# Natural tile order for the first DMA-transposed pair, half-tile handshakes between normalisation and transpose, and a shorter GpSimd statistics chain

A Trainium2 kernel in raw Bass for eight cores, reviewed for correctness before it was run.

## The reference

~~~python
import numpy as np
import jax
import jax.numpy as jnp
def _softmax(x, axis=-1):
    return jax.nn.softmax(x, axis=axis)
def _gelu(x):
    return jax.nn.gelu(x, approximate=True)
def _silu(x):
    return jax.nn.silu(x)
def _sigmoid(x):
    return jax.nn.sigmoid(x)
def _layernorm(x, axis=-1, eps=1e-5):
    m = jnp.mean(x, axis=axis, keepdims=True)
    v = jnp.var(x, axis=axis, keepdims=True)
    return (x - m) / jnp.sqrt(v + eps)
def _scatter_add(tgt, idx, src, axis=0):
    return tgt.at[idx].add(src)
def _segment_sum(src, seg, n):
    return jax.ops.segment_sum(src, seg, n)
kernel_name = 'mk_prb_d1_jaxref_2048_1448e3'
def setup_inputs(seed: int = 0):
    np.random.seed(seed)
    _w = jnp.asarray
    def _L0_attn_setup():
        import jax, jax.numpy as jnp
        import numpy as np
        B, T, D, S = (8, 4096, 2048, 64)
        key = jax.random.key(seed)
        ks = jax.random.split(key, 7)
        sd_in = 1.0 / np.sqrt(D)
        sd_s = 1.0 / np.sqrt(S)
        x = jax.random.normal(ks[0], (B, T, D), jnp.float32)
        Wa = jax.random.uniform(ks[1], (S, D), jnp.float32, -sd_in, sd_in)
        ba = jax.random.uniform(ks[2], (S,), jnp.float32, -sd_in, sd_in)
        Wb = jax.random.uniform(ks[3], (S, D), jnp.float32, -sd_in, sd_in)
        bb = jax.random.uniform(ks[4], (S,), jnp.float32, -sd_in, sd_in)
        Wout = jax.random.uniform(ks[5], (D, S), jnp.float32, -sd_s, sd_s)
        bout = jax.random.uniform(ks[6], (D,), jnp.float32, -sd_s, sd_s)
        return {'x': x, 'Wa': Wa, 'ba': ba, 'Wb': Wb, 'bb': bb, 'Wout': Wout, 'bout': bout}
    _L0_attn_in = _L0_attn_setup()
    def _L0_ffn_setup():
        import jax, jax.numpy as jnp
        import numpy as np
        B, S, D_IN, D_OUT = (4, 2048, 2048, 2048)
        EPS = 1e-10
        key = jax.random.key(seed)
        kx, kw, kb = jax.random.split(key, 3)
        x = jax.random.normal(kx, (B, S, D_IN), dtype=jnp.float32)
        weight = jax.random.normal(kw, (D_OUT, D_IN), dtype=jnp.float32) * 0.02
        bias = jax.random.normal(kb, (D_OUT,), dtype=jnp.float32) * 0.02
        return {'x': x, 'weight': weight, 'bias': bias}
    _L0_ffn_in = _L0_ffn_setup()
    _d = {
        "L0_attn_x": _L0_attn_in["x"],
        "L0_attn_Wa": _L0_attn_in["Wa"],
        "L0_attn_ba": _L0_attn_in["ba"],
        "L0_attn_Wb": _L0_attn_in["Wb"],
        "L0_attn_bb": _L0_attn_in["bb"],
        "L0_attn_Wout": _L0_attn_in["Wout"],
        "L0_attn_bout": _L0_attn_in["bout"],
        "L0_ffn_weight": _L0_ffn_in["weight"],
        "L0_ffn_bias": _L0_ffn_in["bias"],
    }
    _x0 = _d["L0_attn_x"]
    _d["L0_attn_x"] = jax.random.normal(jax.random.fold_in(jax.random.key(seed), 1), (8, 4096, 2048), dtype=_x0.dtype)
    del _x0
    return _d
def reference(L0_attn_x, L0_attn_Wa, L0_attn_ba, L0_attn_Wb, L0_attn_bb, L0_attn_Wout, L0_attn_bout, L0_ffn_weight, L0_ffn_bias):
    def _L0_attn_ref(x, Wa, ba, Wb, bb, Wout, bout):
        import jax, jax.numpy as jnp
        import numpy as np
        B, T, D, S = (8, 4096, 2048, 64)
        a = jnp.tanh(jnp.einsum('btd,sd->bts', x, Wa) + ba)
        b = jnp.tanh(jnp.einsum('btd,sd->bts', x, Wb) + bb)
        def step(h, ab):
            at, bt = ab
            h = at * h + bt
            return (h, h)
        h0 = jnp.zeros((x.shape[0], Wa.shape[0]), x.dtype)
        _, hs = jax.lax.scan(step, h0, (jnp.swapaxes(a, 0, 1), jnp.swapaxes(b, 0, 1)))
        hs = jnp.swapaxes(hs, 0, 1)
        return x + jnp.einsum('bts,ds->btd', hs, Wout) + bout
    def _L0_ffn_ref(x, weight, bias):
        import jax, jax.numpy as jnp
        import numpy as np
        B, S, D_IN, D_OUT = (4, 2048, 2048, 2048)
        EPS = 1e-10
        scale = jnp.mean(jnp.abs(weight))
        w_t = jnp.clip(jnp.round(weight / (scale + EPS)), -1.0, 1.0)
        w_ste = weight + jax.lax.stop_gradient(w_t * scale - weight)
        return jnp.einsum('bsi,oi->bso', x, w_ste) + bias
    x = L0_attn_x
    xn = _layernorm(x, axis=-1)
    x = x + _L0_attn_ref(xn, L0_attn_Wa, L0_attn_ba, L0_attn_Wb, L0_attn_bb, L0_attn_Wout, L0_attn_bout) + _L0_ffn_ref(xn, L0_ffn_weight, L0_ffn_bias)
    return x
~~~

## The kernel before

This version passed the check below.

~~~python
import numpy as np
from contextlib import ExitStack
import concourse.bass as bass
import concourse.mybir as mybir
from concourse.bass_utils import run_bass_kernel_spmd
F32 = mybir.dt.float32
BF16 = mybir.dt.bfloat16
F16 = mybir.dt.float16
I32 = mybir.dt.int32
I16 = mybir.dt.int16
AF = mybir.ActivationFunctionType
OP = mybir.AluOpType
AX = mybir.AxisListType
T, D, S = 4096, 2048, 64
TT = 128
NT = T // TT
NCH = D // 128
NQ = 4
QW = D // NQ
NBANK = 6
NP = NT // 2
HD = D // 2
HC = NCH // 2
NSX = 6
MAGIC = 0x5F3759DF
INV_WN = 1.0 / (D * D)
EPS_W = 1e-10
EPS_LN = 1e-5
ABS_ACT = [c for c in range(NCH - 1) if c % 2 == 0]
ABS_DVE = [c for c in range(NCH - 1) if c % 2 == 1]
N_AA = len(ABS_ACT) + 2
N_AD = len(ABS_DVE) + 2
RND_DVE = [0, 4, 8, 12, 15]
RND_ACT = [c for c in range(NCH) if c not in RND_DVE]
PLAIN = ([(1, 2)] + [(0, q) for q in range(NQ)] + [(1, 0), (1, 1), (1, 3)]
         + [(2, q) for q in range(NQ)] + [(3, 2), (3, 3), (3, 0), (3, 1)])
NPL = len(PLAIN)
NFIRST = 7
PBANK = [6] + [i % NBANK for i in range(NPL - 1)]
SLOTS = [("X", "A11", "B11", None, 0, 0), ("Z", "A12", "B21", "ha0", 0, 0),
         ("X", "S2", "T2", None, 1, 0), ("Y", "S3", "T3", None, 1, 1),
         ("X", "S1", "T1", "hb1", 1, 1), ("Y", "A22", "T4", "hb0", 1, 0),
         ("X", "S4", "B22", "hd", 0, 1)]
NSL = 2 * len(SLOTS)
def unit_no(p, k):
    return NPL + NSL * (p - 2) + k + 1
def last_use(t):
    if t < 4:
        return 1 + max(i for i, (tt, _) in enumerate(PLAIN) if tt == t)
    return unit_no(t // 2, 3 if t % 2 == 0 else 11)
ORD = list(range(6)) + [t for n in range(3, NP) for t in (2 * n + 1, 2 * n)]
POS = {t: i for i, t in enumerate(ORD)}
TURNED = 6
def build():
    nc = bass.Bass("TRN2", target_bir_lowering=False)
    x_d = nc.dram_tensor("x", [T, D], F32, kind="ExternalInput").ap()
    wt_d = nc.dram_tensor("wt", [D, D], F32, kind="ExternalInput").ap()
    wab_d = nc.dram_tensor("wab", [128, NCH * 128], F32, kind="ExternalInput").ap()
    bab_d = nc.dram_tensor("bab", [128, 1], F32, kind="ExternalInput").ap()
    wo_d = nc.dram_tensor("wo", [S, D], F32, kind="ExternalInput").ap()
    bo_d = nc.dram_tensor("bo", [1, D], F32, kind="ExternalInput").ap()
    bi_d = nc.dram_tensor("bi", [1, D], F32, kind="ExternalInput").ap()
    idn_d = nc.dram_tensor("idn", [128, 128], F16, kind="ExternalInput").ap()
    y_d = nc.dram_tensor("y", [T, D], F32, kind="ExternalOutput").ap()
    with ExitStack() as est:
        e = est.enter_context
        def sb(name, shape, dt):
            return e(nc.sbuf_tensor(name, shape, dt))
        def sem(name):
            return e(nc.semaphore(name))
        wbuf = sb("wbuf", [128, NCH * D], F32)
        wab = sb("wab_s", [128, NCH * 128], BF16)
        wocv = sb("wocv", [65, D], BF16)
        sx = sb("sx", [128, NSX * D], F32)
        xnT = sb("xnT", [128, 4 * D], F16)
        hA = sb("hA", [65, 4 * TT], BF16)
        hD = sb("hD", [128, 2 * TT], BF16)
        sa = sb("sa", [64, 2 * TT], F32)
        sb0 = sb("sb0", [64, 2 * TT], F32)
        hs = sb("hs", [64, 2 * TT], F32)
        h_in = sb("h_in", [64, 1], F32)
        bab = sb("bab_s", [128, 1], F32)
        sidn = sb("sidn", [128, 128], F16)
        ones = sb("ones", [128, 128], F32)
        acc = sb("acc", [128, N_AA + N_AD], F32)
        tot = sb("tot", [128, 1], F32)
        scl = sb("scl", [128, 1], F32)
        inv = sb("inv", [128, 1], F32)
        ninv = sb("ninv", [128, 1], F32)
        bst = sb("bst", [128, 2 * 24], F32)
        mv = sb("mv", [128, 4 * 2], F32)
        msq = sb("msq", [128, 2], F32)
        uu = sb("uu", [128, 2], F32)
        yr = sb("yr", [128, 4], F32)
        p1r = sb("p1r", [128, 4], F32)
        nmr = sb("nmr", [128, 4], F32)
        magic = sb("magic", [128, 2], I32)
        two_i = sb("two_i", [128, 2], I32)
        shi = sb("shi", [128, 2], I32)
        pu = e(nc.psum_tensor("pu", [128, NBANK * QW], F32))
        pt = e(nc.psum_tensor("pt", [128, QW], F32))
        pab = e(nc.psum_tensor("pab", [128, 512], F32))
        s_x = [sem(f"s_x{i}") for i in range(NSX)]
        s_st = [sem(f"s_st{i}") for i in range(NSX)]
        s_w = [sem(f"s_w{c}") for c in range(NCH)]
        s_wl = sem("s_wl")
        s_idn = sem("s_idn")
        s_bab = sem("s_bab")
        s_bo = sem("s_bo")
        s_bi = sem("s_bi")
        s_wabl = sem("s_wabl")
        s_wol = sem("s_wol")
        s_wo2 = sem("s_wo2")
        s_brow = sem("s_brow")
        s_ms = sem("s_ms")
        s_aa = sem("s_aa")
        s_ad = sem("s_ad")
        s_sum = sem("s_sum")
        s_inv = sem("s_inv")
        s_hrow = sem("s_hrow")
        s_rnd = sem("s_rnd")
        s_rnv = sem("s_rnv")
        s_tern = sem("s_tern")
        s_T = sem("s_T")
        s_S = sem("s_S")
        s_mv = sem("s_mv")
        s_stats = sem("s_stats")
        s_xnb = sem("s_xnb")
        s_tr = sem("s_tr")
        s_xnT = sem("s_xnT")
        s_dt = sem("s_dt")
        s_ab = sem("s_ab")
        s_tanh = sem("s_tanh")
        s_scan = sem("s_scan")
        s_hsb = sem("s_hsb")
        s_unit = sem("s_unit")
        s_ev = sem("s_ev")
        s_v = sem("s_v")
        block = e(nc.Block())
        ptr = pt[:, :].bitcast(F16)
        def wslot(c):
            return wbuf[:, c * D:(c + 1) * D]
        wh = wbuf[:, :].bitcast(F16)
        def wpart(c, lo, hi):
            return wh[:, 2 * D * c + lo:2 * D * c + hi]
        def wpair(c, lo, hi):
            return wh[:, 2 * D * c:2 * D * (c + 2)].rearrange(
                "p (c w) -> p c w", c=2)[:, :, lo:hi]
        wint = xnT[:, 3 * D:4 * D].bitcast(I16)
        wo2 = wpart(5, HD, D).bitcast(BF16)
        xnb = wpair(6, HD, D)
        def xs(t, lo=0, hi=D):
            return sx[:, (t % NSX) * D + lo:(t % NSX) * D + hi]
        def xT(t, lo=0, hi=D):
            return xnT[:, (t % 4) * D + lo:(t % 4) * D + hi]
        def bank(b):
            if b == NBANK:
                return pt[:, :]
            return pu[:, b * QW:(b + 1) * QW]
        def sfac(n, i):
            c = {1: 0, 2: 1, 3: 2, 4: 3 + n % 2}[i]
            return wpart(c, HD, D)
        def left(p, name, c):
            if name == "A11":
                return xT(2 * p, 128 * c, 128 * (c + 1))
            if name == "A12":
                return xT(2 * p, HD + 128 * c, HD + 128 * (c + 1))
            if name == "A22":
                return xT(2 * p + 1, HD + 128 * c, HD + 128 * (c + 1))
            return sfac(p, int(name[1]))[:, 128 * c:128 * (c + 1)]
        def right(name, c, h):
            slot, lo = {"B11": (0, 0), "B21": (HC, 0), "B22": (HC, HD),
                        "T1": (0, D), "T2": (0, D + HD),
                        "T3": (HC, D), "T4": (HC, D + HD)}[name]
            return wpart(slot + c, lo + h * QW, lo + (h + 1) * QW)
        def slot_bank(p, k):
            x0, z0 = (0, 4) if p % 2 == 0 else (4, 0)
            return {"X": x0, "Y": 2, "Z": z0}[SLOTS[k // 2][0]] + k % 2
        def target(p, k):
            _, _, _, _, tile, half = SLOTS[k // 2]
            return 2 * p + tile, half * HD + (k % 2) * QW
        @block.sync
        def _(sync):
            def load(t):
                if t >= NSX:
                    sync.wait_ge(s_st[t % NSX], 32 * (t // NSX))
                sync.dma_start(out=xs(t), in_=x_d[TT * t:TT * (t + 1), :]
                               ).then_inc(s_x[t % NSX], 16)
            def store(t, lo, hi, evicted, inc=16):
                sync.wait_ge(s_ev, evicted)
                sync.dma_start(out=y_d[TT * t:TT * (t + 1), lo:hi], in_=xs(t, lo, hi)
                               ).then_inc(s_st[t % NSX], 16)
            def turn(t):
                sync.wait_ge(s_xnb, POS[t] + 1)
                sync.wait_ge(s_unit, last_use(t - 4))
                for half in range(2):
                    sync.dma_start_transpose(
                        out=xT(t, half * HD, (half + 1) * HD).rearrange(
                            "p (c w) -> p c w", c=HC),
                        in_=xnb[:, half, :]).then_inc(s_dt, 16)
            load(0)
            load(1)
            for c in range(NCH - 1):
                sync.dma_start(out=wslot(c),
                               in_=wt_d[128 * c:128 * (c + 1), :]
                               ).then_inc(s_w[c], 16)
            c = NCH - 1
            sync.dma_start(out=wbuf[:, c * D:c * D + HD],
                           in_=wt_d[128 * c:128 * (c + 1), 0:HD]).then_inc(s_w[c], 16)
            sync.dma_start(out=wbuf[:, c * D + HD:(c + 1) * D],
                           in_=wt_d[128 * c:128 * (c + 1), HD:D]).then_inc(s_wl, 16)
            load(2)
            load(3)
            sync.wait_ge(s_brow, 1)
            load(4)
            load(5)
            for t in range(4):
                store(t, 0, HD, last_use(t))
                store(t, HD, D, last_use(t))
                if t == 1:
                    load(7)
                    load(6)
            turn(7)
            for p in range(2, NP):
                n, m = p + 1, p + 2
                a, b = 2 * p, 2 * p + 1
                if m < NP:
                    load(2 * m + 1)
                if n < NP:
                    turn(2 * n)
                if m < NP:
                    load(2 * m)
                store(a, 0, HD, unit_no(p, 3))
                store(b, HD, D, unit_no(p, 9))
                if m < NP:
                    turn(2 * m + 1)
                store(b, 0, HD, unit_no(p, 11))
                if p + 1 < NP:
                    store(a, HD, D, unit_no(p, 13))
                else:
                    store(a, HD, HD + QW, unit_no(p, 12))
                    store(a, HD + QW, D, unit_no(p, 13))
            for i in range(NSX):
                tiles = len(range(i, NT, NSX))
                more = 16 if i == (NT - 2) % NSX else 0
                sync.wait_ge(s_st[i], 32 * tiles + more)
        @block.scalar
        def _(scalar):
            scalar.dma_start(out=sidn[:, :], in_=idn_d[:, :]).then_inc(s_idn, 16)
            scalar.dma_start(out=bab[:, :], in_=bab_d[:, :]).then_inc(s_bab, 16)
            scalar.dma_start(out=xs(4)[64:65, :], in_=bo_d[:, :]).then_inc(s_bo, 16)
            scalar.dma_start(out=xs(5)[64:65, :], in_=bi_d[:, :]).then_inc(s_bi, 16)
            def norm(t):
                scalar.wait_ge(s_stats, POS[t] + 1 if t >= TURNED or t in (2, 3) else
                               t // 2 * 2 + 2)
                if t == 3:
                    scalar.wait_ge(s_tern, NCH + 1)
                elif 4 <= t < TURNED:
                    scalar.wait_ge(s_unit, last_use(t - 4))
                i = t % 4
                if t < TURNED:
                    scalar.activation(xT(t), xs(t), AF.Identity, bias=nmr[:, i:i + 1],
                                      scale=yr[:, i:i + 1]).then_inc(s_xnb, 1)
                    return
                if POS[t] == TURNED:
                    scalar.wait_ge(s_T, 8)
                    scalar.wait_ge(s_unit, 14)
                else:
                    scalar.wait_ge(s_dt, 32 * (POS[t] - TURNED))
                two = xs(t).rearrange("p (h w) -> p h w", h=2)
                scalar.activation(xnb, two, AF.Identity, bias=nmr[:, i:i + 1],
                                  scale=yr[:, i:i + 1]).then_inc(s_xnb, 1)
            def resid(t):
                scalar.wait_ge(s_xnb, POS[t] + 1)
                i = t % 4
                scalar.activation(xs(t), xs(t), AF.Identity, bias=nmr[:, i:i + 1],
                                  scale=p1r[:, i:i + 1]).then_inc(s_v, 1)
            def evict_T(t, half):
                scalar.wait_ge(s_tr, 2 * POS[t] + half + 1)
                scalar.copy(xT(t, half * HD, (half + 1) * HD), ptr
                            ).then_inc(s_xnT, 1)
            def gates(n):
                scalar.wait_ge(s_ab, n + 1)
                if n >= 1:
                    scalar.wait_ge(s_scan, n)
                scalar.activation(sa[:, :], pab[0:64, 0:2 * TT], AF.Tanh,
                                  bias=bab[0:64, :])
                scalar.activation(sb0[:, :], pab[64:128, 0:2 * TT], AF.Tanh,
                                  bias=bab[64:128, :]).then_inc(s_tanh, 1)
            def states(n):
                scalar.wait_ge(s_scan, n + 1)
                if n >= 2:
                    scalar.wait_ge(s_unit, 8 * (n - 1) if n < 4 else
                                   unit_no(n - 2, NSL - 1))
                i = n % 2
                if n >= 2:
                    scalar.activation(hD[0:64, i * TT:(i + 1) * TT], hs[:, 0:TT],
                                      AF.Identity, bias=0.0, scale=inv[0:64, :])
                    scalar.activation(hD[64:128, i * TT:(i + 1) * TT], hs[:, TT:2 * TT],
                                      AF.Identity, bias=0.0, scale=ninv[0:64, :])
                scalar.activation(hA[0:64, 2 * i * TT:2 * (i + 1) * TT], hs[:, :],
                                  AF.Identity, bias=0.0, scale=inv[0:64, :]
                                  ).then_inc(s_hsb, 1)
            def absum(c, i, lo, hi):
                scalar.wait_ge(s_w[c], 16)
                if hi > HD and lo > 0:
                    scalar.wait_ge(s_wl, 16)
                if i >= 1:
                    scalar.wait_ge(s_aa, i)
                scalar.activation(pu[:, 0:hi - lo],
                                  wbuf[:, c * D + lo:c * D + hi], AF.Abs,
                                  accum_out=acc[:, i:i + 1]).then_inc(s_aa, 1)
            absum(0, 0, 0, D)
            norm(0)
            norm(1)
            absum(2, 1, 0, D)
            evict_T(0, 0)
            evict_T(0, 1)
            evict_T(1, 0)
            evict_T(1, 1)
            for i, c in enumerate(ABS_ACT):
                if i >= 2:
                    absum(c, i, 0, D)
                if i == 3:
                    resid(0)
                    resid(1)
            absum(NCH - 1, N_AA - 2, 0, QW)
            absum(NCH - 1, N_AA - 1, HD, HD + QW)
            scalar.wait_ge(s_inv, 1)
            scalar.wait_ge(s_bab, 16)
            for i, c in enumerate(RND_ACT):
                scalar.activation(wslot(c).bitcast(I16)[:, 0:D], wslot(c), AF.Identity,
                                  bias=0.0, scale=inv[:, :]).then_inc(s_rnd, 1)
                if i == 7:
                    gates(0)
            states(0)
            for n in range(1, NP):
                a, b = 2 * n, 2 * n + 1
                if n < TURNED // 2:
                    norm(a)
                    evict_T(a, 0)
                    norm(b)
                    evict_T(a, 1)
                    resid(a)
                    evict_T(b, 0)
                    evict_T(b, 1)
                    if n == 2:
                        norm(7)
                    resid(b)
                else:
                    norm(a)
                    resid(a)
                gates(n)
                states(n)
                if 4 <= n + 1 < NP:
                    norm(b + 2)
                if 3 <= n + 1 < NP:
                    resid(b + 2)
        @block.vector
        def _(vector):
            vector.memset(ones[:, :], 1.0)
            vector.memset(h_in[:, :], 0.0).then_inc(s_ms, 1)
            def stats(t):
                vector.wait_ge(s_x[t % NSX], 16 * (t // NSX + 1))
                lo = (t % 2) * 24
                for q in range(4):
                    vector.bn_stats(bst[:, lo + 6 * q:lo + 6 * q + 6],
                                    xs(t, 512 * q, 512 * (q + 1)))
                vector.drain()
                i = 2 * (t % 4)
                vector.bn_aggr(mv[:, i:i + 2], bst[:, lo:lo + 24]).then_inc(s_mv, 1)
            def scan(n):
                vector.wait_ge(s_tanh, n + 1)
                if n >= 1:
                    vector.wait_ge(s_hsb, n)
                vector.tensor_tensor_scan(hs[:, :], sa[:, :], sb0[:, :], h_in[:, 0:1],
                                          OP.mult, OP.add).then_inc(s_scan, 1)
                vector.drain()
                vector.tensor_copy(h_in[:, 0:1], hs[:, 2 * TT - 1:2 * TT])
            def add_to(out, b):
                vector.scalar_tensor_tensor(out, bank(b), scl[:, :], out,
                                            OP.mult, OP.add).then_inc(s_ev, 1)
            def plain(u):
                t, q = PLAIN[u]
                vector.wait_ge(s_v, POS[t] + 1)
                vector.wait_ge(s_unit, u + 1)
                add_to(xs(t, q * QW, (q + 1) * QW), PBANK[u])
            def take(p, k):
                t, lo = target(p, k)
                vector.wait_ge(s_v, POS[t] + 1)
                before = [j for j in range(k) if target(p, j) == (t, lo)]
                if before:
                    vector.wait_ge(s_ev, unit_no(p, before[-1]))
                vector.wait_ge(s_unit, unit_no(p, k))
                add_to(xs(t, lo, lo + QW), slot_bank(p, k))
            def absum(c, i, lo, hi):
                vector.wait_ge(s_w[c], 16)
                if hi > HD and lo > QW:
                    vector.wait_ge(s_wl, 16)
                vector.tensor_reduce(acc[:, N_AA + i:N_AA + i + 1],
                                     wbuf[:, c * D + lo:c * D + hi], axis=AX.X,
                                     op=OP.add, apply_absolute_value=True
                                     ).then_inc(s_ad, 1)
            def ternary(c):
                of = wint if c in RND_DVE else wslot(c).bitcast(I16)[:, 0:D]
                if c in RND_DVE:
                    vector.wait_ge(s_rnv, RND_DVE.index(c) + 2)
                else:
                    vector.wait_ge(s_rnd, RND_ACT.index(c) + 1)
                vector.tensor_scalar(wpart(c, 0, D), of, -1.0, 1.0,
                                     OP.max, OP.min).then_inc(s_tern, 1)
            def rounded(c):
                vector.wait_ge(s_tern, RND_DVE[RND_DVE.index(c) - 1] + 2)
                vector.tensor_scalar(wint, wslot(c), inv[:, :], None,
                                     OP.mult).then_inc(s_rnv, 1)
            def t1(c):
                vector.tensor_tensor(wpair(c, D, D + HD), wpair(c, HD, D),
                                     wpair(c, 0, HD), OP.subtract).then_inc(s_T, 1)
            def t3(c):
                vector.tensor_tensor(wpair(HC + c, D, D + HD), wpair(HC + c, HD, D),
                                     wpair(c, HD, D), OP.subtract).then_inc(s_T, 1)
            def t2(c):
                vector.tensor_tensor(wpair(c, D + HD, 2 * D), wpair(HC + c, D, D + HD),
                                     wpair(c, 0, HD), OP.add).then_inc(s_T, 1)
            def t4(c):
                vector.tensor_tensor(wpair(HC + c, D + HD, 2 * D), wpair(HC + c, 0, HD),
                                     wpair(c, D + HD, 2 * D), OP.subtract
                                     ).then_inc(s_T, 1)
            def s13(n):
                a, b = 2 * n, 2 * n + 1
                if n < TURNED // 2:
                    vector.wait_ge(s_xnT, 4 * n + 4)
                else:
                    vector.wait_ge(s_dt, 32 * (2 * n + 2 - TURNED))
                vector.tensor_tensor(sfac(n, 1), xT(b, 0, HD), xT(b, HD, D), OP.add
                                     ).then_inc(s_S, 1)
                vector.tensor_tensor(sfac(n, 3), xT(a, 0, HD), xT(b, 0, HD), OP.subtract
                                     ).then_inc(s_S, 1)
            def s2(n):
                vector.wait_ge(s_S, 4 * (n - 2) + 2)
                vector.tensor_tensor(sfac(n, 2), sfac(n, 1), xT(2 * n, 0, HD),
                                     OP.subtract).then_inc(s_S, 1)
            def s4(n):
                vector.wait_ge(s_S, 4 * (n - 2) + 3)
                vector.tensor_tensor(sfac(n, 4), xT(2 * n, HD, D), sfac(n, 2),
                                     OP.subtract).then_inc(s_S, 1)
            stats(0)
            stats(1)
            vector.wait_ge(s_bo, 16)
            vector.wait_ge(s_bi, 16)
            vector.tensor_tensor(wocv[64:65, :], xs(4)[64:65, :], xs(5)[64:65, :],
                                 OP.add).then_inc(s_brow, 1)
            for i, c in enumerate(ABS_DVE):
                absum(c, i, 0, D)
            absum(NCH - 1, N_AD - 2, QW, HD)
            absum(NCH - 1, N_AD - 1, HD + QW, D)
            vector.wait_ge(s_sum, 1)
            vector.reduce_sum(tot[:, :], pab[:, 256:256 + N_AA + N_AD], axis=AX.X)
            vector.drain()
            vector.tensor_scalar(scl[:, :], tot[:, :], INV_WN, EPS_W, OP.mult, OP.add)
            vector.drain()
            vector.reciprocal(inv[:, :], scl[:, :]).then_inc(s_inv, 1)
            vector.drain()
            for i, lo in enumerate((0, HD)):
                vector.tensor_scalar(wint[:, lo:lo + HD], wslot(0)[:, lo:lo + HD],
                                     inv[:, :], None, OP.mult).then_inc(s_rnv, 1)
                vector.wait_ge(s_rnv, i + 1)
                vector.tensor_scalar(wpart(0, lo, lo + HD), wint[:, lo:lo + HD],
                                     -1.0, 1.0, OP.max, OP.min).then_inc(s_tern, 1)
            for c in range(NCH):
                if c > 0:
                    ternary(c)
                if c == 5:
                    stats(2)
                elif c == 8:
                    stats(3)
                elif c == 13:
                    scan(0)
                elif c == 9:
                    vector.tensor_scalar(ninv[:, :], inv[:, :], -1.0, None, OP.mult
                                         ).then_inc(s_inv, 1)
                if c + 2 in RND_DVE:
                    rounded(c + 2)
            stats(4)
            stats(5)
            for u in range(NFIRST):
                plain(u)
            plain(7)
            for c in range(0, HC, 2):
                t1(c)
            scan(1)
            t3(0)
            t3(2)
            plain(8)
            plain(9)
            stats(ORD[6])
            t3(4)
            t3(6)
            plain(10)
            stats(ORD[7])
            plain(11)
            vector.wait_ge(s_T, 8)
            t2(0)
            t2(2)
            plain(12)
            plain(13)
            t2(4)
            t2(6)
            plain(14)
            s13(2)
            s2(2)
            s4(2)
            plain(15)
            scan(2)
            for p in range(2, NP):
                n, m = p + 1, p + 2
                take(p, 0)
                take(p, 1)
                if p == 2:
                    vector.wait_ge(s_T, 12)
                    t4(0)
                    t4(2)
                take(p, 2)
                take(p, 3)
                if p == 2:
                    t4(4)
                    t4(6)
                take(p, 4)
                take(p, 5)
                if m < NP:
                    stats(2 * m + 1)
                take(p, 6)
                take(p, 7)
                if m < NP:
                    stats(2 * m)
                take(p, 8)
                if n < NP:
                    scan(n)
                take(p, 9)
                if n < NP:
                    s13(n)
                take(p, 10)
                if n < NP:
                    s2(n)
                take(p, 11)
                if n < NP:
                    s4(n)
                take(p, 12)
                take(p, 13)
        @block.tensor
        def _(tensor):
            used = {}
            def turn(t, half):
                if half == 0:
                    tensor.wait_ge(s_xnb, POS[t] + 1)
                if POS[t] > 0 or half > 0:
                    tensor.wait_ge(s_xnT, 2 * POS[t] + half)
                if t == 2 and half == 0:
                    tensor.wait_ge(s_ev, 1)
                for c in range(8):
                    lo = half * HD + 128 * c
                    ins = tensor.transpose(ptr[:, 128 * c:128 * (c + 1)],
                                           xT(t, lo, lo + 128), sidn[:, :])
                ins.then_inc(s_tr, 1)
            def gate(n):
                if n < TURNED // 2:
                    tensor.wait_ge(s_xnT, 4 * n + 4)
                else:
                    tensor.wait_ge(s_dt, 32 * (2 * n + 2 - TURNED))
                if n >= 1:
                    tensor.wait_ge(s_tanh, n)
                two = xnT[:, (2 * n % 4) * D:(2 * n % 4 + 2) * D].rearrange(
                    "p (t w) -> p t w", t=2)
                for c in range(NCH):
                    ins = tensor.matmul(pab[:, 0:2 * TT], wab[:, 128 * c:128 * (c + 1)],
                                        two[:, :, 128 * c:128 * (c + 1)],
                                        start=(c == 0), stop=(c == NCH - 1))
                ins.then_inc(s_ab, 1)
            def plain_part(u, lo, hi):
                t, q = PLAIN[u]
                b = PBANK[u]
                if lo == 0:
                    if b in used:
                        tensor.wait_ge(s_ev, used[b])
                    used[b] = u + 1
                for c in range(lo, hi):
                    tensor.matmul(bank(b), xT(t, 128 * c, 128 * (c + 1)),
                                  wpart(c, q * QW, (q + 1) * QW), start=(c == 0),
                                  stop=False)
            def plain_mix(u):
                t, q = PLAIN[u]
                tensor.wait_ge(s_hsb, t // 2 + 1)
                tensor.matmul(bank(PBANK[u]), hA[:, (t % 4) * TT:(t % 4 + 1) * TT],
                              wocv[:, q * QW:(q + 1) * QW], start=False, stop=True
                              ).then_inc(s_unit, 1)
            def plain(u):
                plain_part(u, 0, NCH)
                plain_mix(u)
            def slot(p, k):
                _, lname, rname, state, _, _ = SLOTS[k // 2]
                b = slot_bank(p, k)
                h = k % 2
                tensor.wait_ge(s_ev, used[b])
                used[b] = unit_no(p, k)
                if p == 2 and rname[0] == "T":
                    tensor.wait_ge(s_T, {"1": 4, "3": 8, "2": 12, "4": 16}[rname[1]])
                if lname[0] == "S":
                    tensor.wait_ge(s_S, 4 * (p - 2) + {"1": 1, "3": 2, "2": 3, "4": 4
                                                       }[lname[1]])
                fresh = lname in ("A11", "A12", "S3")
                for c in range(HC):
                    ins = tensor.matmul(bank(b), left(p, lname, c), right(rname, c, h),
                                        start=(fresh and c == 0),
                                        stop=(state is None and c == HC - 1),
                                        skip_group_check=not fresh)
                i = p % 2
                if state is not None:
                    tensor.wait_ge(s_hsb, p + 1)
                if state == "ha0":
                    ins = tensor.matmul(bank(b), hA[:, 2 * i * TT:(2 * i + 1) * TT],
                                        wocv[:, h * QW:(h + 1) * QW],
                                        start=False, stop=True,
                                        skip_group_check=not fresh)
                elif state == "hb0":
                    ins = tensor.matmul(bank(b), hA[:, (2 * i + 1) * TT:2 * (i + 1) * TT],
                                        wocv[:, h * QW:(h + 1) * QW],
                                        start=False, stop=True,
                                        skip_group_check=not fresh)
                elif state == "hb1":
                    ins = tensor.matmul(bank(b), hA[:, (2 * i + 1) * TT:2 * (i + 1) * TT],
                                        wocv[:, HD + h * QW:HD + (h + 1) * QW],
                                        start=False, stop=True,
                                        skip_group_check=not fresh)
                elif state == "hd":
                    if p == 2:
                        tensor.wait_ge(s_wo2, 32)
                    ins = tensor.matmul(bank(b), hD[:, i * TT:(i + 1) * TT],
                                        wo2[:, h * QW:(h + 1) * QW],
                                        start=False, stop=True,
                                        skip_group_check=not fresh)
                ins.then_inc(s_unit, 1)
            tensor.wait_ge(s_idn, 16)
            turn(0, 0)
            turn(0, 1)
            turn(1, 0)
            turn(1, 1)
            def busy(n):
                for _ in range(n):
                    tensor.matmul(bank(5), xnT[:, 0:128], xnT[:, 0:QW], start=True,
                                  stop=True)
            tensor.wait_ge(s_ms, 1)
            tensor.wait_ge(s_xnT, 4)
            tensor.wait_ge(s_w[NCH - 2], 16)
            busy(5)
            tensor.wait_ge(s_w[NCH - 1], 16)
            busy(4)
            tensor.wait_ge(s_wl, 16)
            busy(2)
            tensor.wait_ge(s_aa, N_AA)
            tensor.wait_ge(s_ad, N_AD)
            tensor.matmul(pab[:, 256:256 + N_AA + N_AD], ones[:, :], acc[:, :],
                          start=True, stop=True).then_inc(s_sum, 1)
            busy(6)
            for c in range(NCH):
                if c == 0:
                    tensor.wait_ge(s_tern, 1)
                    for u in (1, 2, 5, 6):
                        plain_part(u, 0, 1)
                    tensor.wait_ge(s_tern, 2)
                    for u in (3, 4, 0):
                        plain_part(u, 0, 1)
                else:
                    tensor.wait_ge(s_tern, c + 2)
                    for u in range(NFIRST):
                        plain_part(u, c, c + 1)
                if c == 6:
                    tensor.wait_ge(s_wabl, 16)
                    gate(0)
            tensor.wait_ge(s_brow, 1)
            tensor.wait_ge(s_hrow, 1)
            tensor.wait_ge(s_wol, 16)
            for u in range(NFIRST):
                plain_mix(u)
            turn(2, 0)
            plain_part(7, 0, HC)
            turn(2, 1)
            plain_part(7, HC, NCH)
            plain_mix(7)
            turn(3, 0)
            plain_part(8, 0, HC)
            turn(3, 1)
            plain_part(8, HC, NCH)
            gate(1)
            plain_part(9, 0, NCH)
            plain_mix(8)
            plain_mix(9)
            plain(10)
            turn(4, 0)
            plain(11)
            turn(4, 1)
            plain(12)
            turn(5, 0)
            plain(13)
            turn(5, 1)
            plain(14)
            gate(2)
            plain(15)
            for p in range(2, NP):
                n = p + 1
                for k in range(NSL):
                    slot(p, k)
                    if n < NP and k == 6:
                        gate(n)
        @block.gpsimd
        def _(g):
            g.memset(magic[:, :], MAGIC)
            g.memset(two_i[:, :], 2)
            def chain(first, last):
                k = last - first + 1
                i = first % 4
                both = mv[:, 2 * i:2 * (i + k)].rearrange("p (t s) -> p s t", s=2)
                r = yr[:, i:i + k]
                u, m, h = uu[:, 0:k], msq[:, 0:k], shi[:, 0:k]
                g.wait_ge(s_mv, POS[last] + 1)
                if last >= 4:
                    g.wait_ge(s_xnb, POS[last - 4] + 1)
                    g.wait_ge(s_v, POS[last - 4] + 1)
                g.drain()
                g.tensor_scalar(u, both[:, 1, :], EPS_LN, None, OP.add)
                g.drain()
                g.tensor_tensor(h, u.bitcast(I32), two_i[:, 0:k], OP.divide)
                g.tensor_scalar(u, u, -0.5, None, OP.mult)
                g.drain()
                g.tensor_tensor(r.bitcast(I32), magic[:, 0:k], h, OP.subtract)
                for _i in range(3):
                    for c in range(k):
                        g.drain()
                        g.tensor_scalar(m[:, c:c + 1], r[:, c:c + 1], r[:, c:c + 1], u[:, c:c + 1],
                                        OP.mult, OP.mult)
                        g.drain()
                        g.tensor_scalar(r[:, c:c + 1], m[:, c:c + 1], 1.5, r[:, c:c + 1], OP.add, OP.mult)
                g.drain()
                g.tensor_tensor(nmr[:, i:i + k], both[:, 0, :], r, OP.mult)
                g.tensor_scalar(p1r[:, i:i + k], r, 1.0, None, OP.add)
                g.drain()
                g.tensor_scalar(nmr[:, i:i + k], nmr[:, i:i + k], -1.0, None, OP.mult)
                g.drain().then_inc(s_stats, k)
            chain(0, 1)
            g.wait_ge(s_wl, 16)
            g.dma_start(out=wab[:, :], in_=wab_d[:, :]).then_inc(s_wabl, 16)
            g.dma_start(out=wocv[0:64, :], in_=wo_d[:, :]).then_inc(s_wol, 16)
            g.wait_ge(s_inv, 1)
            for i in range(4):
                g.tensor_scalar(hA[64:65, i * TT:(i + 1) * TT], ones[64:65, :],
                                inv[64:65, :], None, OP.mult)
            g.drain().then_inc(s_hrow, 1)
            chain(2, 2)
            chain(3, 3)
            chain(4, 5)
            for t in ORD[TURNED:TURNED + 2]:
                chain(t, t)
            g.wait_ge(s_unit, 14)
            g.wait_ge(s_T, 8)
            g.dma_start(out=wo2[0:64, :], in_=wo_d[:, HD:D]).then_inc(s_wo2, 16)
            g.dma_start(out=wo2[64:128, :], in_=wo_d[:, HD:D]).then_inc(s_wo2, 16)
            for t in ORD[TURNED + 2:]:
                chain(t, t)
    return nc
_CACHE = {}
def kernel(L0_attn_x, L0_attn_Wa, L0_attn_ba, L0_attn_Wb, L0_attn_bb,
           L0_attn_Wout, L0_attn_bout, L0_ffn_weight, L0_ffn_bias):
    f32 = np.float32
    x = np.ascontiguousarray(np.asarray(L0_attn_x, dtype=f32))
    wab = np.concatenate([np.asarray(L0_attn_Wa, dtype=f32),
                          np.asarray(L0_attn_Wb, dtype=f32)], axis=0)
    wab = np.ascontiguousarray(wab.reshape(128, NCH, 128).transpose(2, 1, 0)
                               ).reshape(128, NCH * 128)
    bab = np.concatenate([np.asarray(L0_attn_ba, dtype=f32),
                          np.asarray(L0_attn_bb, dtype=f32)]).reshape(128, 1)
    wo = np.ascontiguousarray(np.asarray(L0_attn_Wout, dtype=f32).T)
    bo = np.asarray(L0_attn_bout, dtype=f32).reshape(1, D)
    wt = np.ascontiguousarray(np.asarray(L0_ffn_weight, dtype=f32).T)
    bi = np.asarray(L0_ffn_bias, dtype=f32).reshape(1, D)
    if "nc" not in _CACHE:
        _CACHE["nc"] = build()
    nc = _CACHE["nc"]
    idn = np.eye(128, dtype=f32).astype(np.float16)
    shared = dict(wab=wab, bab=bab, wo=wo, bo=bo, bi=bi, wt=wt, idn=idn)
    in_maps = [dict(shared, x=np.ascontiguousarray(x[b])) for b in range(8)]
    res = run_bass_kernel_spmd(nc, in_maps, core_ids=list(range(8)))
    out = np.stack([np.asarray(res.results[b]["y"]) for b in range(8)], axis=0)
    return out.astype(np.float32, copy=False)
~~~

## The change

The change makes the path from normalisation to DMA transpose finer-grained. Each turned tile is normalised in two halves into `xnb`, each half has its own transpose semaphore `s_dt[half]`, and the next tile's half may be written as soon as the same half of the previous tile has been transposed. Tiles 6 and 7 now go in natural order, so `turn(6)` can be issued during the plain phase, and later pairs have both turns issued two pairs ahead. On GpSimd the Newton iteration shares drains between columns, and the negated mean product is folded into one instruction.

~~~diff
--- before.py
+++ after.py
@@ -47,11 +47,13 @@
 def last_use(t):
     if t < 4:
         return 1 + max(i for i, (tt, _) in enumerate(PLAIN) if tt == t)
     return unit_no(t // 2, 3 if t % 2 == 0 else 11)
-ORD = list(range(6)) + [t for n in range(3, NP) for t in (2 * n + 1, 2 * n)]
+ORD = list(range(8)) + [t for n in range(4, NP) for t in (2 * n + 1, 2 * n)]
 POS = {t: i for i, t in enumerate(ORD)}
 TURNED = 6
+def normed(t, half):
+    return POS[t] + 1 if t < TURNED else TURNED + 2 * (POS[t] - TURNED) + half + 1
 def build():
     nc = bass.Bass("TRN2", target_bir_lowering=False)
     x_d = nc.dram_tensor("x", [T, D], F32, kind="ExternalInput").ap()
     wt_d = nc.dram_tensor("wt", [D, D], F32, kind="ExternalInput").ap()
@@ -127,9 +129,9 @@
         s_stats = sem("s_stats")
         s_xnb = sem("s_xnb")
         s_tr = sem("s_tr")
         s_xnT = sem("s_xnT")
-        s_dt = sem("s_dt")
+        s_dt = [sem(f"s_dt{h}") for h in range(2)]
         s_ab = sem("s_ab")
         s_tanh = sem("s_tanh")
         s_scan = sem("s_scan")
         s_hsb = sem("s_hsb")
@@ -190,15 +192,15 @@
                 sync.wait_ge(s_ev, evicted)
                 sync.dma_start(out=y_d[TT * t:TT * (t + 1), lo:hi], in_=xs(t, lo, hi)
                                ).then_inc(s_st[t % NSX], 16)
             def turn(t):
-                sync.wait_ge(s_xnb, POS[t] + 1)
                 sync.wait_ge(s_unit, last_use(t - 4))
                 for half in range(2):
+                    sync.wait_ge(s_xnb, normed(t, half))
                     sync.dma_start_transpose(
                         out=xT(t, half * HD, (half + 1) * HD).rearrange(
                             "p (c w) -> p c w", c=HC),
-                        in_=xnb[:, half, :]).then_inc(s_dt, 16)
+                        in_=xnb[:, half, :]).then_inc(s_dt[half], 16)
             load(0)
             load(1)
             for c in range(NCH - 1):
                 sync.dma_start(out=wslot(c),
@@ -217,25 +219,26 @@
             for t in range(4):
                 store(t, 0, HD, last_use(t))
                 store(t, HD, D, last_use(t))
                 if t == 1:
+                    load(6)
                     load(7)
-                    load(6)
+                if t == 2:
+                    turn(6)
             turn(7)
             for p in range(2, NP):
-                n, m = p + 1, p + 2
+                m = p + 2
                 a, b = 2 * p, 2 * p + 1
                 if m < NP:
                     load(2 * m + 1)
-                if n < NP:
-                    turn(2 * n)
-                if m < NP:
                     load(2 * m)
                 store(a, 0, HD, unit_no(p, 3))
                 store(b, HD, D, unit_no(p, 9))
                 if m < NP:
                     turn(2 * m + 1)
                 store(b, 0, HD, unit_no(p, 11))
+                if m < NP:
+                    turn(2 * m)
                 if p + 1 < NP:
                     store(a, HD, D, unit_no(p, 13))
                 else:
                     store(a, HD, HD + QW, unit_no(p, 12))
@@ -264,15 +267,16 @@
                     return
                 if POS[t] == TURNED:
                     scalar.wait_ge(s_T, 8)
                     scalar.wait_ge(s_unit, 14)
-                else:
-                    scalar.wait_ge(s_dt, 32 * (POS[t] - TURNED))
-                two = xs(t).rearrange("p (h w) -> p h w", h=2)
-                scalar.activation(xnb, two, AF.Identity, bias=nmr[:, i:i + 1],
-                                  scale=yr[:, i:i + 1]).then_inc(s_xnb, 1)
+                for half in range(2):
+                    if POS[t] > TURNED:
+                        scalar.wait_ge(s_dt[half], 16 * (POS[t] - TURNED))
+                    scalar.activation(xnb[:, half, :], xs(t, half * HD, (half + 1) * HD),
+                                      AF.Identity, bias=nmr[:, i:i + 1],
+                                      scale=yr[:, i:i + 1]).then_inc(s_xnb, 1)
             def resid(t):
-                scalar.wait_ge(s_xnb, POS[t] + 1)
+                scalar.wait_ge(s_xnb, normed(t, 1))
                 i = t % 4
                 scalar.activation(xs(t), xs(t), AF.Identity, bias=nmr[:, i:i + 1],
                                   scale=p1r[:, i:i + 1]).then_inc(s_v, 1)
             def evict_T(t, half):
@@ -344,9 +348,9 @@
                     resid(a)
                     evict_T(b, 0)
                     evict_T(b, 1)
                     if n == 2:
-                        norm(7)
+                        norm(6)
                     resid(b)
                 else:
                     norm(a)
                     resid(a)
@@ -430,9 +434,10 @@
                 a, b = 2 * n, 2 * n + 1
                 if n < TURNED // 2:
                     vector.wait_ge(s_xnT, 4 * n + 4)
                 else:
-                    vector.wait_ge(s_dt, 32 * (2 * n + 2 - TURNED))
+                    for half in range(2):
+                        vector.wait_ge(s_dt[half], 16 * (2 * n + 2 - TURNED))
                 vector.tensor_tensor(sfac(n, 1), xT(b, 0, HD), xT(b, HD, D), OP.add
                                      ).then_inc(s_S, 1)
                 vector.tensor_tensor(sfac(n, 3), xT(a, 0, HD), xT(b, 0, HD), OP.subtract
                                      ).then_inc(s_S, 1)
@@ -565,9 +570,10 @@
             def gate(n):
                 if n < TURNED // 2:
                     tensor.wait_ge(s_xnT, 4 * n + 4)
                 else:
-                    tensor.wait_ge(s_dt, 32 * (2 * n + 2 - TURNED))
+                    for half in range(2):
+                        tensor.wait_ge(s_dt[half], 16 * (2 * n + 2 - TURNED))
                 if n >= 1:
                     tensor.wait_ge(s_tanh, n)
                 two = xnT[:, (2 * n % 4) * D:(2 * n % 4 + 2) * D].rearrange(
                     "p (t w) -> p t w", t=2)
@@ -722,29 +728,32 @@
                 r = yr[:, i:i + k]
                 u, m, h = uu[:, 0:k], msq[:, 0:k], shi[:, 0:k]
                 g.wait_ge(s_mv, POS[last] + 1)
                 if last >= 4:
-                    g.wait_ge(s_xnb, POS[last - 4] + 1)
-                    g.wait_ge(s_v, POS[last - 4] + 1)
+                    g.wait_ge(s_xnb, normed(ORD[POS[last] - 4], 1))
+                    g.wait_ge(s_v, POS[last] - 3)
                 g.drain()
                 g.tensor_scalar(u, both[:, 1, :], EPS_LN, None, OP.add)
                 g.drain()
                 g.tensor_tensor(h, u.bitcast(I32), two_i[:, 0:k], OP.divide)
-                g.tensor_scalar(u, u, -0.5, None, OP.mult)
                 g.drain()
                 g.tensor_tensor(r.bitcast(I32), magic[:, 0:k], h, OP.subtract)
+                g.tensor_scalar(u, u, -0.5, None, OP.mult)
+                cols = [slice(c, c + 1) for c in range(k)]
                 for _i in range(3):
-                    for c in range(k):
-                        g.drain()
-                        g.tensor_scalar(m[:, c:c + 1], r[:, c:c + 1], r[:, c:c + 1], u[:, c:c + 1],
+                    g.drain()
+                    for c in cols:
+                        g.tensor_scalar(m[:, c], r[:, c], r[:, c], u[:, c],
                                         OP.mult, OP.mult)
-                        g.drain()
-                        g.tensor_scalar(r[:, c:c + 1], m[:, c:c + 1], 1.5, r[:, c:c + 1], OP.add, OP.mult)
+                    g.drain()
+                    for c in cols:
+                        g.tensor_scalar(r[:, c], m[:, c], 1.5, r[:, c],
+                                        OP.add, OP.mult)
                 g.drain()
-                g.tensor_tensor(nmr[:, i:i + k], both[:, 0, :], r, OP.mult)
+                for c in cols:
+                    g.tensor_scalar(nmr[:, i + c.start:i + c.stop], both[:, 0, c], -1.0,
+                                    r[:, c], OP.mult, OP.mult)
                 g.tensor_scalar(p1r[:, i:i + k], r, 1.0, None, OP.add)
-                g.drain()
-                g.tensor_scalar(nmr[:, i:i + k], nmr[:, i:i + k], -1.0, None, OP.mult)
                 g.drain().then_inc(s_stats, k)
             chain(0, 1)
             g.wait_ge(s_wl, 16)
             g.dma_start(out=wab[:, :], in_=wab_d[:, :]).then_inc(s_wabl, 16)
~~~

## The check

The check is the build for the chip, then a run in the instruction-level simulator with its race detector on. The run must end, and the outputs must be finite and agree with the reference within bounds. The ways it can end:

A. it passes
B. a data race: two accesses to the same memory (SBUF, PSUM or DRAM) that nothing orders, a PSUM bank conflict among them
C. a semaphore race: a wait that different increments can meet, or an increment or clear that is not ordered with a wait and can change what the wait sees
D. deadlock or hang: instructions wait on each other for ever, whether the build finds the cycle, the simulator stops, or the run times out
E. NaN or inf turns up in an output or on the way
F. wrong values: finite, but they differ from the reference by more than the check allows
G. a read of memory that was never written or still holds another tile's data, or an access out of bounds
H. the build refuses the kernel: no space, an operand or instruction that the hardware rules do not allow, or a check of the builder such as low-precision accumulation
I. the chip stops the program with an error

## The review, before the run

**Counting `s_xnb`.** Only `norm` on ScalarE increments it. Tiles 0 to 5 add 1 each, and every turned tile now adds 2, one per half. `normed` therefore gives 7 and 8 for tile 6 (`POS` 6), and 9 and 10 for tile 7 (`POS` 7). `turn`, `resid` and `chain` all use this numbering, so ScalarE must call `norm` in the order of the new `ORD`: 6, 7, 9, 8, 11, 10 and so on.

**ScalarE program order, least trusted.** The edit replaces `norm(7)` by `norm(6)` under `if n == 2:`. The rest of the loop is unchanged.
- n=1 runs `norm(2)` and `norm(3)`; with tiles 0 and 1, `s_xnb` is 4.
- n=2 runs `norm(4)`, `norm(5)`, `norm(6)`, then `resid(5)`, `gates(2)`, `states(2)`. `s_xnb` is now 6 + 2 = 8.
- The tail of n=2 skips `norm(b + 2)` because `4 <= n + 1` is false for 3. It takes `if 3 <= n + 1 < NP: resid(b + 2)`, which is `resid(7)`.
- `resid(7)` executes `scalar.wait_ge(s_xnb, normed(t, 1))`, which is a wait for 10.

The counter is at 8, and only later instructions of this same in-order queue could raise it. ScalarE waits for itself for ever. In the old version `norm(7)` had already run here, and the wait was for 7.

Even past this point, n=3 takes `norm(a)` with a=6, so tile 6 would be normalised twice. No call ever reaches `norm(7)`: the guard first admits `norm(b + 2)` at n=3, with tile 9.

**What stops with it.**
- SyncE sits in `turn(7)` at `s_xnb >= 9`.
- Loads 8 and 9 come after that, so VectorE stops in `stats(9)` after `take(2, 5)`, waiting on `s_x[3]`.
- TensorE stops in `gate(3)`, which needs 32 on each `s_dt[half]`; only `turn(6)` has added 16.
- GpSimd stops in `chain(9, 9)` at `s_mv >= 9`.

**Can something fail earlier?**
- `norm(6)` writes `xnb` after `s_T >= 8` and `s_unit >= 14`. T1 and T3 have then read the top-right weight quarter, and plain units with q 2 and 3 are done. Safe.
- `turn(6)` writes xnT slot 2 after `s_unit >= 12`, the last plain unit of tile 2; `gate(1)` precedes that unit on TensorE. Safe.
- `load(6)` and `load(7)` wait for 32 on `s_st[0]` and `s_st[1]`, both halves of stores 0 and 1. Safe.
- `stats(6)` and `stats(7)` reuse mv slots 2 and 3 after `plain(8)` has seen `s_v >= 3`. `resid(2)` follows `norm(3)`, which needs `s_stats >= 4`, so chains 2 and 3 have finished. Safe.
- In `chain`, `h` reads `u` before a drain, and `u` is scaled after it. Columns are disjoint and a drain separates `m` from `r`. The operand `both[:, 0, c]` is [128, 1], a legal shape. Safe.
- `chain(9)` reuses column 1, last read for tile 5, but names `ORD[4]`, tile 4. This looks weak. However, `stats(9)` follows `take(2, 4)`, which waits for `s_v >= 6`, so `s_mv` orders it. Safe, and not reached.
- The two halves of a transpose use separate semaphores and one issuing queue. Safe.
- Numerics: negating the mean before multiplying by r changes nothing of note.

No race, uninitialised read or NaN precedes the stall, and every shape builds. The run cannot end.

Chances: A 2%, B 2%, C 1%, D 92%, E 0.5%, F 1%, G 0.5%, H 1%, I 0%.

Forecast: D.

## The result

The version deadlocked.

~~~text
DeadlockException: Deadlock detected!
simulate(): machine quiescent with 5 timeline(s) still parked — deadlock:
  core 0 I-1048: parked on SemWait { wait: SyncWait { sync_type: semaphore, id: 103, ant_name: Some("s_x3"), wait_mode: sem_ge_imm, wait_value: Some(32), wait_reg: None }, receive_overhead_ns: 11 }
  core 0 I-2623: parked on SemWait { wait: SyncWait { sync_type: semaphore, id: 153, ant_name: Some("s_dt0"), wait_mode: sem_ge_imm, wait_value: Some(32), wait_reg: None }, receive_overhead_ns: 12 }
  core 0 I-5088: parked on SemWait { wait: SyncWait { sync_type: semaphore, id: 148, ant_name: Some("s_mv"), wait_mode: sem_ge_imm, wait_value: Some(9), wait_reg: None }, receive_overhead_ns: 8 }
  core 0 I-513: parked on SemWait { wait: SyncWait { sync_type: semaphore, id: 150, ant_name: Some("s_xnb"), wait_mode: sem_ge_imm, wait_value: Some(10), wait_reg: None }, receive_overhead_ns: 4 }
  core 0 I-96: parked on SemWait { wait: SyncWait { sync_type: semaphore, id: 150, ant_name: Some("s_xnb"), wait_mode: sem_ge_imm, wait_value: Some(9), wait_reg: None }, receive_overhead_ns: 0 }
  Core 0: ACT waits for an instruction of its own.
  Core 0: ACT is stuck at I-513 (EventSemaphore, just before kernel.py:280): s_xnb (Sem150) is 8 and must be >= 10. ACT I-518 (Activation, kernel.py:274) would add 1, but comes 5 instructions after this wait, on the same engine; 49 more instructions would add to it.
  Core 0: DVE is stuck at I-1048 (EventSemaphore, just before kernel.py:371): s_x3 (Sem103) is 16 and must be >= 32. SP I-101 (DMACopy, kernel.py:189) would add 16, but comes 5 instructions after I-96, where SP is stuck; 3 more instructions would add to it.
  Core 0: PE is stuck at I-2623 (EventSemaphore, just before kernel.py:581): s_dt0 (Sem153) is 16 and must be >= 32. SP I-97 (DmaTransposeAnt, kernel.py:199) would add 16, but comes 1 instruction after I-96, where SP is stuck; 24 more instructions would add to it.
  Core 0: PL is stuck at I-5088 (EventSemaphore, just after kernel.py:774): s_mv (Sem148) is 8 and must be >= 9. DVE I-1054 (BNStatsAggregate, kernel.py:375) would add 1, but comes 6 instructions after I-1048, where DVE is stuck; 23 more instructions would add to it.
  Core 0: SP is stuck at I-96 (EventSemaphore, just before kernel.py:199): s_xnb (Sem150) is 8 and must be >= 9. ACT I-518 (Activation, kernel.py:274) would add 1, but comes 5 instructions after I-513, where ACT is stuck; 49 more instructions would add to it.
~~~

## The repair

A later version passed the same check. Against the failing version:

~~~diff
--- before.py
+++ after.py
@@ -351,14 +351,18 @@
                     if n == 2:
                         norm(6)
                     resid(b)
-                else:
+                elif n > 3:
                     norm(a)
                     resid(a)
                 gates(n)
+                if n == 2:
+                    norm(7)
                 states(n)
-                if 4 <= n + 1 < NP:
+                if n == 2:
+                    resid(6)
+                    resid(7)
+                elif 3 <= n < NP - 1:
                     norm(b + 2)
-                if 3 <= n + 1 < NP:
                     resid(b + 2)
         @block.vector
         def _(vector):
@@ -729,8 +733,8 @@
                 u, m, h = uu[:, 0:k], msq[:, 0:k], shi[:, 0:k]
                 g.wait_ge(s_mv, POS[last] + 1)
                 if last >= 4:
-                    g.wait_ge(s_xnb, normed(ORD[POS[last] - 4], 1))
-                    g.wait_ge(s_v, POS[last] - 3)
+                    g.wait_ge(s_xnb, normed(last - 4, 1))
+                    g.wait_ge(s_v, POS[last - 4] + 1)
                 g.drain()
                 g.tensor_scalar(u, both[:, 1, :], EPS_LN, None, OP.add)
                 g.drain()
~~~

## Which parts matter

Each of these was run through the same check:

- only the part of the repair at lines 354 to 354 (from `else:`) of the failing version: deadlocked, as before
- only the part of the repair at lines 358 to 361 (from `states(n)`) of the failing version: failed with a data race ("RaceCondition: Single-core race (core 0) / READ(sx) without proper synchronization with prior op WRITE(sx) which is Activation instruction #65, but this READ is only synchronized with Activation instructions through #61. / Prior Instruction I-519 : ACT Activation out=[dt.float32@sx_set:[[12288, 128], [1, 2048]]] in=[dt.float32@sx_set:[[12288, 128], [1, 2048]], dt.float32@nmr_set+2:[[4, 128], [1, 1]], dt.float32@p1r_set+2:[[4, 128], [1, 1]], 0] func=ActivationFunctionType.Identity  update:S[s_v]++1")
- only the part of the repair at lines 732 to 733 (from `g.wait_ge(s_xnb, normed(ORD[POS[last] - 4], 1))`) of the failing version: deadlocked, as before
- the repair without its part at lines 354 to 354 (from `else:`) of the failing version: failed with a data race ("RaceCondition: Single-core race (core 0) / READ(sx) without proper synchronization with prior op WRITE(sx) which is Activation instruction #65, but this READ is only synchronized with Activation instructions through #61. / Prior Instruction I-519 : ACT Activation out=[dt.float32@sx_set:[[12288, 128], [1, 2048]]] in=[dt.float32@sx_set:[[12288, 128], [1, 2048]], dt.float32@nmr_set+2:[[4, 128], [1, 1]], dt.float32@p1r_set+2:[[4, 128], [1, 1]], 0] func=ActivationFunctionType.Identity  update:S[s_v]++1")
- the repair without its part at lines 358 to 361 (from `states(n)`) of the failing version: deadlocked, as before
- the repair without its part at lines 732 to 733 (from `g.wait_ge(s_xnb, normed(ORD[POS[last] - 4], 1))`) of the failing version: passed the check

## Why

The change swaps tiles 6 and 7 in `ORD`, so that tile 6 is turned first. On ScalarE only one call follows the swap: `norm(7)` under `if n == 2:` becomes `norm(6)`. The rest of the loop still serves the old order, in which tile 7 was normalised in trip n=2 and tile 6 in trip n=3.

**The deadlock.** Tiles 0 to 5 each add 1 to `s_xnb`, and a turned tile adds 2. `norm(6)` in trip n=2 brings the counter to 6 + 2 = 8. At the end of that trip `4 <= n + 1 < NP` is false, so no `norm` runs there. `3 <= n + 1 < NP` is true, so `resid(7)` runs. It waits for `normed(7, 1)` = 6 + 2·1 + 1 + 1 = 10.

In code order this wait is I-513, and the next instruction that adds to `s_xnb` is I-518, later on the same engine. So the waiter comes first, and the holder stands behind it in the same stream. I-518 is the first half of `norm(a)` in trip n=3, where a=6: tile 6 a second time. No call to `norm(7)` exists anywhere.

The other four engines follow:
- SyncE waits in `turn(7)` for `normed(7, 0)` = 9, which ScalarE would raise behind I-513.
- VectorE waits in `stats(9)` for `s_x3` >= 32. That load stands behind `turn(7)` on SyncE.
- TensorE waits in `gate(3)` for `s_dt0` >= 16·(6+2−6) = 32. Only `turn(6)` has added 16, and the next increment is the transpose right behind I-96.
- GpSimd waits in `chain(9, 9)` for `s_mv` >= 9, behind VectorE's `stats(9)`.

**The repair.** Two parts are both needed.

The part at lines 358 to 361 calls `norm(7)` after `gates(n)` in trip n=2, then `resid(6)` and `resid(7)` after `states(n)`. The counter can now reach 10 before the wait for 10. With this part missing, the run deadlocks.

The part at line 354 turns `else:` into `elif n > 3:`, which drops the leftover `norm(6)` and `resid(6)` of trip n=3. With the deadlock lifted and that line left alone, the run fails with a race on `sx`. The printed write starts at `sx` offset 0 and uses `nmr_set+2`, which fits tile 6 (6 % 6 = 0, 6 % 4 = 2).

The instruction id tells which write it is. In the failing version the wait of `resid(7)`, right after `states(2)`, is I-513. With the part at lines 358 to 361 in, `norm(7)` puts five instructions (three waits, two activations) before `states(2)`, so the wait of the first `resid(6)` becomes I-518 and its activation I-519. The printed write is the first `resid(6)`, not the repeated one.

The numbers in the message fit this if ScalarE's four DMA starts are counted with its activations and copies: the second half of `norm(7)` is #61, the three activations of `states(2)` are #62 to #64, and the first `resid(6)` is #65. The reader is not printed. ScalarE's own repeated `norm(6)` fits: it reads `xs(6)`, which the first `resid(6)` overwrites in place. ScalarE's wait in `resid(7)` for `s_xnb` >= 10 orders it behind its own work through the second half of `norm(7)`, #61. The waits of the repeated `norm(6)`, on `s_stats`, `s_T` and `s_unit`, do not name the first `resid(6)`.

So the failing version held two faults from one stale loop, and the first hid the second. The two parts cure both: each tile is normalised once and gets its residual once, in the order of `ORD`.

The part at lines 732 to 733, in `chain`, has nothing to do with it. Alone it leaves the deadlock, and the repair without it passes.

**Not settled.** Whether `norm(7)` must stand after `gates(n)`, or could stand directly after `norm(6)`, is not run. What values the repeated `resid(6)` would have produced is also not shown.

## On a chip

Yes: ScalarE would wait for increments that only its own later instructions can make, so the kernel would hang until the execution timeout. This rests on the code and on the Trainium skill's "Debugging Trainium Hangs", which lists an unsatisfiable set of semaphore waits as a cause of hangs. No chip run is shown.

## The review in hindsight

The review was right in letter and cause. The deciding step was to walk ScalarE's program trip by trip against the new `ORD` and keep a running count of `s_xnb`: "The counter is at 8, and only later instructions of this same in-order queue could raise it." It also found that no call reaches `norm(7)`, and it placed the other four engines at the waits that the tool then printed.

It noted as well that "tile 6 would be normalised twice" in trip n=3. The runs of parts show this to be a second fault that must be removed on its own, since the version with only the deadlock lifted fails with a race. Its judgement that the changed waits in `chain` looked weak but were safe agrees with the pass of the repair without lines 732 to 733. No real flaw stands out.

## What to carry to other kernels

When an order table changes, walk every engine's hand-written loop against the new order, including the special cases at the seam between prologue and steady state. Write the running value of each counted semaphore beside each wait, and check that each tile is produced exactly once and before the first wait that names it on the same engine. After finding a deadlock, keep reading: a leftover duplicate behind it can be a race of its own, because a repeated read may not be ordered after an in-place write that came before it, even on the same engine.
